# A change to a kernel

A Trainium2 kernel in raw Bass. Each change is traced through the code before it is run; then its result is given, and at the end why.

## The inputs

From the reference program:

~~~python
kernel_name = 'mk_gnn_ffn_d1_gnn_r32_45f451'
~~~

The reference program's inputs, by name, type and shape:

~~~text
x: float32 [3125, 256]
src: int32 [50000]
dst: int32 [50000]
edge_weight: float32 [50000]
L0_gnn_W1: float32 [256, 256]
L0_gnn_b1: float32 [256]
L0_gnn_W2: float32 [256, 256]
L0_gnn_b2: float32 [256]
L0_gnn_eps: float32 [1]
L0_gnn_offset: float32 [256]
L0_gnn_scale: float32 [256]
L0_ffn_Wr: float32 [256, 8]
L0_ffn_br: float32 [8]
L0_ffn_ln_g: float32 [8, 256]
L0_ffn_ln_b: float32 [8, 256]
L0_ffn_W1: float32 [8, 256, 1024]
L0_ffn_b1: float32 [8, 1024]
L0_ffn_W2: float32 [8, 1024, 256]
L0_ffn_b2: float32 [8, 256]
~~~

## The kernel

This version passes the check below. Parts that the changes do not touch are left out, as marked.

~~~python
from contextlib import ExitStack
import numpy as np
import concourse.bass as bass
from concourse import mybir
ALU = mybir.AluOpType
ACT = mybir.ActivationFunctionType
AX_X = mybir.AxisListType.X
F32 = mybir.dt.float32
F16 = mybir.dt.float16
BF16 = mybir.dt.bfloat16
I32 = mybir.dt.int32
U32 = mybir.dt.uint32
P = 128
def moe_gnn_program(nc, x, src, dst, edge_weight, gW1, gb1, gW2, gb2, geps, goffset, gscale,
                    Wr, br, ln_g, ln_b, W1, b1, W2, b2, sum_d):
    N, D = x.shape
    E = src.shape[0]
    NE, _, H = W1.shape
    KC, HC = D // P, H // P
    NT = (N + P - 1) // P
    LAST = N - (NT - 1) * P
    NB = NT
# ... lines 23 to 44 stand in the diff
    FT = (N * KTOP + NE * (P - 1)) // P
    XR = 4
    FT += -FT % XR
    WSCALE = 32.0
    WE = 2 * KC * H
    assert WE == 2 * HC * D
    PREP2 = 3
# ... lines 52 to 58 stand in the diff
        def sb(name, shape, dt):
            return ctx.enter_context(nc.sbuf_tensor(name, shape, dt))
        def sem(name):
            return ctx.enter_context(nc.semaphore(name))
        bank = [ctx.enter_context(nc.psum_tensor(f"bank{i}", [P, 512], F32)) for i in range(8)]
        Wall = sb("Wall", [P, 2 * NE * WE], F16)
        RA = sb("RA", [P, (NT + 1) * D], F32)
        RB = sb("RB", [P, NT * D], F32)
# ... lines 67 to 69 left out
        def f32view(t, at, n):
            return t[:, 2 * at:2 * (at + n)].bitcast(F32)
        def w2_part(e, a, part):
            pieces = Wall[:, W2BASE + e * WE + a * 2 * H:W2BASE + e * WE + (a + 1) * 2 * H]
# ... lines 74 to 81 stand in the diff
        at = w2f + PREP2 * WE // 2
# ... lines 83 to 88 left out
        at = 0
# ... lines 90 to 94 left out
        for k in range(3):
            spread_d.append(f32view(Wall, at, RG * NB)[0:NB, :].rearrange("p (t b) -> p t b", b=NB))
# ... lines 97 to 116 stand in the diff
        pos_i, pos_j = (f32view(Wall, at + k * P, P).bitcast(I32) for k in range(1, 3))
        at += 3 * P
        blk_h = f32view(Wall, at, (EC + 1) // 2).bitcast(F16)[:, 0:EC]
# ... lines 120 to 149 stand in the diff
        for q in range(2):
# ... lines 151 to 160 left out
        aggT, h1T, xT = ([rec_all[:, (2 * k + q) * D:(2 * k + q + 1) * D] for q in range(2)] for k in range(3))
# ... lines 162 to 168 stand in the diff
        iota_h = sb("iota_h", [P, 256], F16)
        tile_at = sb("tile_at", [P, NT], F32)
        part_i = sb("part_i", [P, 1], F32)
# ... lines 172 to 178 stand in the diff
        b1T = sb("b1T", [P, NE * HC], F32)
# ... lines 180 to 186 left out
        eps1 = sb("eps1", [P, 1], F32)
# ... lines 188 to 190 left out
        rstd = sb("rstd", [P, NT], F32)
        nmr = sb("nmr", [P, NT], F32)
# ... lines 193 to 199 stand in the diff
        at += 96
        room_i, room_f = small[:, at:at + 33].bitcast(I32), small[:, at + 34:at + 67]
# ... lines 202 to 208 stand in the diff
        rt = gbuf[:, :, :].rearrange("p a d -> p (a d)")
# ... lines 210 to 214 left out
        topv = rslice(3, 2 * NT).rearrange("p (k t) -> p k t", k=2)
# ... lines 216 to 221 stand in the diff
        r_posf = rslice(2, RC)
# ... lines 223 to 236 left out
        code_row = sem("code_row")
        steps_ready = sem("steps_ready")
        spread_built = sem("spread_built")
# ... lines 240 to 245 stand in the diff
        stats_done = sem("stats_done")
# ... lines 247 to 254 left out
        act_step = sem("act_step")
        pool_step = sem("pool_step")
        xl_scaled = sem("xl_scaled")
        xl_done = sem("xl_done")
        eps_ready = sem("eps_ready")
        acc_set = sem("acc_set")
        xl_stored = sem("xl_stored")
# ... lines 262 to 268 left out
        bias_mm = sem("bias_mm")
        payload_set = sem("payload_set")
        hot_built = sem("hot_built")
        words_built = sem("words_built")
        sort_built = sem("sort_built")
        sort_mm = sem("sort_mm")
        recs_taken = sem("recs_taken")
        gathered = [sem(f"gathered{j}") for j in range(RING)]
        sw_built = sem("sw_built")
        agg_mm = sem("agg_mm")
        agg_added = sem("agg_added")
# ... lines 280 to 285 left out
        t_out = sem("t_out")
# ... lines 287 to 320 left out
        block = ctx.enter_context(nc.Block())
        FULL = (NT - 1) * P
        STORES = 16 * 2 * (NT // G + 1)
        def groups(c):
            return (CH[c] + RG - 1) // RG
# ... lines 326 to 341 stand in the diff
        def _(sp):
# ... lines 343 to 345 left out
            for a, t in ((src, e_key), (dst, e_idx), (edge_weight, ew)):
                sp.dma_start(t[0:EREST, EFULL:EC], a[EFULL * P:E].rearrange("(p c) -> p c", c=1)).then_inc(edges_in, 16)
# ... lines 348 to 364 left out
            for g in range(NT // G):
# ... lines 366 to 374 stand in the diff
                    sp.dma_start(rows[N:N + P, h * P:(h + 1) * P], zrow).then_inc(spare_zeroed, 16)
            sp.wait_ge(xl_stored, 16 * (NT // G + 1))
            sp.wait_ge(acc_set, NT // G)
# ... lines 378 to 381 left out
            sp.dma_start(x1[:, 0:XEARLY, :], x[0:XEARLY * P, :].rearrange("(t p) d -> p t d", p=P)).then_inc(x_early, 16)
# ... lines 383 to 423 left out
        def _(pool):
            steps = [0]
            def link(ins):
                steps[0] += 1
                ins.then_inc(pool_step, 1)
                pool.wait_ge(pool_step, steps[0])
# ... lines 430 to 447 left out
            link(pool.affine_select(out=upto[:, :], in_=upto[:, :], compare_op=ALU.is_ge, fill=0.0, base=0,
# ... lines 449 to 477 stand in the diff
                pool.wait_ge(recs_taken, c + 1)
# ... lines 479 to 487 stand in the diff
            for g in range(NT // G):
# ... lines 489 to 491 left out
                rows = x1[:, G * g:G * (g + 1), :]
# ... lines 493 to 523 left out
        def _(pe):
# ... lines 525 to 537 left out
            def starts_of_blocks(c):
                pe.wait_ge(totals_ready, c + 1)
                mm(ranks[0:NB, 160:161], above[0:NB, 0:NB], incl[:, CH[c] - 1:CH[c]], start=True, stop=True).then_inc(block_starts, 1)
            def ends_of_pairs(c):
                pe.wait_ge(pairs_ready, c + 1)
# ... lines 543 to 549 stand in the diff
                w = len(cols) * NB
# ... lines 551 to 567 left out
                if 0 <= i - at["place"] < groups(c):
                    places(c, i - at["place"])
            def sort_step(c, k):
                n, s = T0[c] + k, (T0[c] + k) % SR
# ... lines 572 to 607 stand in the diff
                if j:
                    pe.wait_ge(w_done, j)
                for hc in range(HC // 2):
                    for kc in range(KC):
                        w = kc * H + (HC // 2 * a + hc) * P
# ... lines 613 to 639 stand in the diff
                        ln_b_product(CONV_AT[i + 1])
            pe.wait_ge(agg_added, STEPS)
# ... lines 642 to 762 left out
        def _(act):
            act.nop().then_inc(gelu_done, 4)
# ... lines 765 to 794 stand in the diff
                               scale=biasT[:, 64 + KC * e + a:65 + KC * e + a]).then_inc(w_hi, 1)
            def w2_high(e, a, load):
                act.wait_ge(staged, 16 * (load + 1))
# ... lines 798 to 808 stand in the diff
            for n in range(-2, NT + 2 * G + 3):
                t = n + 2
                if 0 <= t < NT:
# ... lines 812 to 818 stand in the diff
                    if t >= 2:
                        act.wait_ge(lg_mm, t - 1)
                    act.activation(xT[t % 2], bank[5 + t % 2][:, 0:D], ACT.Copy).then_inc(r_out, 1)
# ... lines 822 to 882 left out
        def _(dve):
            steps = [0]
            def link(ins):
                steps[0] += 1
                ins.then_inc(dve_step, 1)
                dve.wait_ge(dve_step, steps[0])
# ... lines 889 to 909 left out
            def bases(c):
# ... lines 911 to 922 left out
                link(dve.scalar_tensor_tensor(out=pairs_n, in0=last_n, scalar=1.0, in1=first_n, op0=ALU.add, op1=ALU.subtract))
# ... lines 924 to 948 stand in the diff
                n, w = sum(groups(j) for j in range(c)) + k, len(cols)
# ... lines 950 to 955 left out
            def take_places(c, k):
# ... lines 957 to 959 left out
                dve.tensor_reduce(pos_f[:, cols[0]:cols[-1] + 1], bank[4 + n % 2][:, 0:w * NB].rearrange("p (t b) -> p t b", b=NB),
                                  AX_X, ALU.max).then_inc(place_taken, 1)
            def lanes(c):
                C, c0 = CH[c], T0[c]
# ... lines 964 to 972 stand in the diff
                    column_hots(c, i)
# ... lines 974 to 981 left out
                if 0 <= i - at["spread"] < groups(c):
                    spread(c, i - at["spread"])
                if 0 <= i - at["take"] < groups(c):
# ... lines 985 to 1000 left out
            def coefficients(nth, lo, hi):
                dve.wait_ge(root_done, nth)
                refine(rstd[:, lo:hi], lnt[:, 2, lo:hi], lnt[:, 1, lo:hi])
                link(dve.scalar_tensor_tensor(out=nmr[:, lo:hi], in0=lnt[:, 0, lo:hi], scalar=-0.5, in1=rstd[:, lo:hi],
# ... lines 1005 to 1023 stand in the diff
                    spread(0, k)
                take_places(0, k)
            lanes(0)
            for h, (lo, hi) in enumerate(((0, 2 * G), (2 * G, NT))):
                for t in range(lo, hi):
                    if t % G == 0:
                        dve.wait_ge(x_group[t // G], 32 if t // G == NT // G - 1 else 16)
                    dve.bn_stats(stats[:, t, :], x_in[:, t, :]).then_inc(stats_done, 1)
                dve.wait_ge(stats_done, hi)
# ... lines 1033 to 1097 stand in the diff
                dve.scalar_tensor_tensor(out=Wall[:, e * WE + (KC + a) * H:e * WE + (KC + a + 1) * H],
# ... lines 1099 to 1103 left out
                dve.tensor_tensor(b1T[:, at:at + HC // 2], biasT[:, at:at + HC // 2],
                                  bank[7][:, 0:HC // 2], ALU.add).then_inc(w_done, 1)
            def w2_low(e, a, n):
                dve.wait_ge(w_hi, n + 1)
                dve.scalar_tensor_tensor(out=w2_part(e, a, 1), in0=w2_staged(a), scalar=WSCALE, in1=w2_part(e, a, 0),
                                         op0=ALU.mult, op1=ALU.subtract).then_inc(w_done, 1)
            def late(j):
                w2_low(LATE[j // 2], j % 2, len(CONV) + j)
# ... lines 1112 to 1118 stand in the diff
                    if c + 2 < NCH:
                        rank_part(c + 2, i - 2)
                    if c + 1 < NCH:
# ... lines 1122 to 1132 stand in the diff
                            w1_low(CONV_AT[i])
# ... lines 1134 to 1334 left out
~~~

## The check

Each version is built for the chip and then run in the instruction-level simulator with its race detector on. The run must end, and the outputs must be finite and agree with the reference within bounds. A version can fail by a data race, a semaphore race, a deadlock, NaN or inf, wrong values, a read of memory that it has not written, or a refusal by the build. The simulator fills memory that was never written with NaN and refuses most reads of bytes that still belong to an earlier tile.

## Change 1, to the kernel above

~~~diff
--- before.py
+++ after.py
@@ -23,22 +23,25 @@
     EC = (E + P - 1) // P
     EFULL = E // P
     EREST = E - EFULL * P
-    CH = (72, 96, 110, EC - 278)
+    CH = (79, 104, 104, EC - 287)
     NCH = len(CH)
     T0 = [sum(CH[:c]) for c in range(NCH)]
-    SN = [(C + NB - 1 + 1) // 2 * 2 for C in CH]
+    SN = [-(-(C + NB - 1) // 4) * 4 for C in CH]
     SB = [sum(SN[:c]) for c in range(NCH)]
     STEPS = sum(SN)
     CMAX = max(CH) + max(CH) % 2
-    assert CMAX <= P
+    assert max(SN) <= P
     RG = 20
     RING = 32
-    LEAD = 3
+    LEAD = 6
+    SWR = 8
+    LAG = 4
     SR = 8
-    BASE = NB + 1
-    KMID = NT // 2 + 1
-    KOFF = KMID * P
-    BIG = 32768.0
+    PACK = 4
+    KOFF = (NT // 2 + 1) * P
+    BIG = float(1 << 20)
+    SHIFT = 14
+    XSCALE = 1024.0
     KTOP = 2
     LN_EPS, GNN_EPS = 1e-5, 1e-10
     RC = KTOP * NT
@@ -52,7 +55,7 @@
     LATE = (4, 5, 6, 7, 3)
     G = 5
     assert NT % G == 0
-    xl_d = nc.dram_tensor("xl_d", (N, D), F32, kind="Internal").ap()
+    xl_d = nc.dram_tensor("xl_d", (N, 2 * D), F16, kind="Internal").ap()
     xn_d = nc.dram_tensor("xn_d", (N + P, D), F32, kind="Internal").ap()
     biasrow_d = nc.dram_tensor("biasrow_d", (3, (NE + 1) * D), BF16, kind="Internal").ap()
     with ExitStack() as ctx:
@@ -74,8 +77,8 @@
             return pieces.rearrange("p (c two d) -> p c two d", two=2, d=D)[:, :, part, :]
         w2f = W2BASE // 2
         x_in = f32view(Wall, w2f, NT * D).rearrange("p (t d) -> p t d", d=D)
-        xl = f32view(Wall, w2f + NT * D, NT * D).rearrange("p (t d) -> p t d", d=D)
-        ring = f32view(Wall, 2 * w2f - RING * D, RING * D)
+        x_parts = f32view(Wall, w2f + NT * D, NT * D).bitcast(F16).rearrange("p (t d) -> p t d", d=2 * D)
+        ring = f32view(Wall, 2 * w2f - RING * D, RING * D).bitcast(F16)
         acc = RA[:, :].rearrange("p (t d) -> p t d", d=D)
         h2, xn = acc, acc
         x1 = RB[:, :].rearrange("p (t d) -> p t d", d=D)
@@ -97,20 +100,14 @@
             at += RG * NB
         incl, base = (f32view(Wall, at + k * P, P)[0:NB, :] for k in range(2))
         at += 2 * P
-        PAY = 5
+        PAY = 4
         epay = f32view(Wall, at, EC * PAY).rearrange("p (c k) -> p c k", k=PAY)
         e16 = f32view(Wall, at, EC * PAY).bitcast(F16).rearrange("p (c k two) -> p c k two", k=PAY, two=2)
-        eb16 = f32view(Wall, at, EC * PAY).bitcast(BF16).rearrange("p (c k two) -> p c k two", k=PAY, two=2)
-        nwords, wwords = e16[:, :, 2, :], eb16[:, :, 3, :]
         at += EC * PAY
         lo_hot = f32view(Wall, at, SR * P // 2).bitcast(F16).rearrange("p (s n) -> p s n", s=SR)
         at += SR * P // 2
-        lo_node = f32view(Wall, at, SR * P).rearrange("p (s n) -> p s n", s=SR)
-        at += SR * P
-        lo_wt = f32view(Wall, at, SR * P).rearrange("p (s n) -> p s n", s=SR)
-        at += SR * P
-        lo_rest = f32view(Wall, at, SR * P // 2).bitcast(BF16).rearrange("p (s n) -> p s n", s=SR)
-        at += SR * P // 2
+        lo_word = f32view(Wall, at, SR * 2 * P).rearrange("p (s k n) -> p s k n", s=SR, k=2)
+        at += SR * 2 * P
         hi16 = f32view(Wall, at, SR * P // 2).bitcast(F16).rearrange("p (s n) -> p s n", s=SR)
         at += SR * P // 2
         pos_f = f32view(Wall, at, P)
@@ -120,30 +117,46 @@
         at += (EC + 1) // 2
         blk_i = f32view(Wall, at, EC).bitcast(I32)
         at += EC
-        k_up = f32view(Wall, at, EC)
+        off_zero = f32view(Wall, at, EC)
         at += EC
+        w_s = f32view(Wall, at, EC)
+        at += EC
+        idx_s, idx_t = (f32view(Wall, at + k * P, P) for k in range(2))
+        tile_hot = [f32view(Wall, at + k * P, P) for k in range(2, 4)]
+        at += 4 * P
         sel = f32view(Wall, at, P).bitcast(F16)[0:NB, :]
         at += P
         after = f32view(Wall, at, P).bitcast(F16)[0:NB, :]
         at += P
-        row25 = f32view(Wall, at, 256)[0:1, :]
-        at += 256
-        step_v = f32view(Wall, at, 256)[0:1, :]
-        at += 256
+        row_b, row_t = (f32view(Wall, at + k * P, P)[0:1, :] for k in range(2))
+        row_i = f32view(Wall, at + 2 * P, P)[0:1, :].bitcast(I32)
+        at += 3 * P
         small25 = f32view(Wall, at, 64)[0:NB, :]
         at += 64
         assert at <= w2f
-        rank_s, rank_e, first_n, last_n, pairs_n, some_n, ends_n, starts_n, delta_n, code_n, down_n = (
-            small25[:, k:k + 1] for k in range(11))
+        rank_s, first_n, last_n, pairs_n, some_n, ends_n, starts_n, delta_n, shift_n, down_n = (
+            small25[:, k:k + 1] for k in range(10))
         first_i, last_i = (small25[:, k:k + 1].bitcast(I32) for k in range(12, 14))
-        code_h = small25[:, 14:15].bitcast(F16)[:, 0:1]
+        down_h, delta_h = (small25[:, k:k + 1].bitcast(F16)[:, 0:1] for k in range(14, 16))
+        tile_col = f32view(Wall, at, 1)
+        w_max = f32view(Wall, at + 1, 2)
+        w_top = f32view(Wall, at + 3, 1)[0:1, :]
+        w_exp = f32view(Wall, at + 4, 2).bitcast(I32)
+        at += 8
+        assert at <= w2f
         rec_all = gbuf[:, :, :].rearrange("p a d -> p (a d)")
         rec_i = rec_all[:, 0:EC].bitcast(I32)
-        rec_f = rec_all[:, EC:3 * EC].rearrange("p (c k) -> p c k", k=2)
-        assert 3 * EC + STEPS // 2 <= 8 * D
-        step_tab = rec_all[0:1, 3 * EC:3 * EC + STEPS // 2].bitcast(I32)
-        iota_c = RB[:, NT * D - BASE * P // 2:NT * D].bitcast(F16)
-        XEARLY = (NT * D - BASE * P // 2) // D
+        rec_key, rec_w, rec_r = (rec_all[:, EC + k * STEPS:EC + (k + 1) * STEPS] for k in range(3))
+        at = EC + 3 * STEPS
+        at += at % 2
+        above_big = rec_all[:, at:at + P // 2].bitcast(BF16)
+        iota_k = rec_all[:, at + P // 2:at + P].bitcast(F16)
+        assert at + P <= 8 * D
+        SWF = SWR * 2 * P // 2
+        TABF = STEPS // PACK
+        XEARLY = (NT * D - SWF - 2 * TABF) // D
+        Sw = RB[:, NT * D - SWF:NT * D].bitcast(F16).rearrange("p (s k n) -> p s k n", s=SWR, k=2)
+        blk_tab, slot_tab = (RB[0:1, NT * D - SWF - k * TABF:NT * D - SWF - (k - 1) * TABF].bitcast(I32) for k in (1, 2))
         xs = [RA[:, q * D:(q + 1) * D] for q in range(XR)]
         at = XR * D
         xhi, xlo, hhi, hlo, h32, ysb = [], [], [], [], [], []
@@ -162,7 +175,6 @@
         ident = sb("ident", [P, P], F32)
         ones = sb("ones", [P, P], F32)
         above = sb("above", [P, P], F32)
-        above_big = sb("above_big", [P, P], F16)
         upto = sb("upto", [32, 32], F32)
         iota_i = RA[:, 0:256].bitcast(I32)
         iota_f = sb("iota_f", [P, P], F32)
@@ -172,7 +184,9 @@
         zero_h = sb("zero_h", [P, 256], F16)
         one_h = sb("one_h", [P, 1], F16)
         one_b = sb("one_b", [3, P], BF16)
-        Sw = sb("Sw", [P, 4, P], F32)
+        w_scale = sb("w_scale", [P, 1], F32)
+        w_back = sb("w_back", [P, 1], F32)
+        small = sb("small", [P, 4 * P], F32)
         exp_tab = sb("exp_tab", [1, FT // XR], I32)
         exp_row = sb("exp_row", [1, FT + XR + FT // XR], F32)
         biasT = sb("biasT", [P, P], F32)
@@ -193,7 +207,6 @@
         mean1 = sb("mean1", [P, NT], F32)
         warm = sb("warm", [P, 1], F32)
         ends = sb("ends", [P, 1], F32)
-        small = Sw[:, :, :].rearrange("p s n -> p (s n)")
         stats = small[:, 0:NT * 6].rearrange("p (t s) -> p t s", s=6)
         at = NT * 6
         cnt, cprev, first = (small[:, at + 32 * k:at + 32 * (k + 1)] for k in range(3))
@@ -202,7 +215,6 @@
         at += 68
         past = small[0:32, at:at + P].bitcast(F16)
         assert at + P <= 4 * P
-        gate = sb("gate", [P, 2, NT], F32)
         rows_in = stage[:, 0:P]
         e_key, e_idx = (stage[:, (k + 1) * 400:(k + 1) * 400 + EC].bitcast(I32) for k in range(2))
         ew = stage[:, 1200:1200 + EC]
@@ -216,6 +228,7 @@
         topi = rslice(4, 2 * NT).rearrange("p (k t) -> p k t", k=2)
         r_ok = rslice(5, NT)
         r_e = rslice(6, NT)
+        gate = rt[:, 900:900 + 2 * NT].rearrange("p (k t) -> p k t", k=2)
         r_oh = rt[:, 1400:1400 + NE * RC // 2].bitcast(F16)
         r_cum = rt[:, 1600:1600 + NE * RC // 2].bitcast(F16)
         r_pos = rt[:, 0:NE * RC]
@@ -240,6 +253,18 @@
         place_mm = sem("place_mm")
         place_taken = sem("place_taken")
         eps_in = sem("eps_in")
+        x_read = sem("x_read")
+        w_peak = sem("w_peak")
+        w_rows = sem("w_rows")
+        w_tops = sem("w_tops")
+        scale_ready = sem("scale_ready")
+        scale_mm = sem("scale_mm")
+        hi_rows = sem("hi_rows")
+        sw_hi = sem("sw_hi")
+        idx_out = sem("idx_out")
+        idx_turned = sem("idx_turned")
+        idx_back = sem("idx_back")
+        idx_mm = sem("idx_mm")
         x1_cleared = sem("x1_cleared")
         x_early = sem("x_early")
         x_late = sem("x_late")
@@ -326,16 +351,18 @@
         def group_cols(c, k):
             return range(k * RG, min((k + 1) * RG, CH[c]))
         def sort_tick(c, k):
-            return 1 + k * (CH[c] - 9) // CH[c + 1]
+            return 1 + k * (CH[c] - 14) // CH[c + 1]
+        def records_tick(c):
+            return sort_tick(c, CH[c + 1] - 1) + LAG + 2
         def rank_ticks(c):
             n = groups(c)
             return dict(total=n + 2, start=n + 4, base=n + 6, ends=n + 8, codes=n + 10, row=n + 12, table=n + 14,
-                        spread=n + 7, place=n + 9, take=n + 10, words=n + 15 if n < 4 else 2 * n + 11)
+                        spread=n + 11, place=n + 13, take=n + 14, words=2 * n + 15)
         CONV = [(e, k, a) for e in range(NE) for k in range(2 if e < PREP2 else 1) for a in range(2)]
         CONV_LOAD = {}
         for e, k, a in CONV:
             CONV_LOAD.setdefault((e, k), len(CONV_LOAD))
-        CONV_AT = {4 + 6 * j: j for j in range(len(CONV))}
+        CONV_AT = {4 + 11 * j // 2: j for j in range(len(CONV))}
         assert max(CONV_AT) < SN[-1]
         LATE_AT = {2 + 4 * j: j for j in range(2 * (len(LATE) - 1))}
         @block.sync
@@ -366,9 +393,9 @@
                 sp.wait_ge(xl_done, G * (g + 1))
                 full = G - 1 if g == NT // G - 1 else G
                 at = g * G * P
-                sp.dma_start(xl_d[at:at + full * P, :].rearrange("(t p) d -> p t d", p=P), xl[:, G * g:G * g + full, :]
+                sp.dma_start(xl_d[at:at + full * P, :].rearrange("(t p) d -> p t d", p=P), x_parts[:, G * g:G * g + full, :]
                              ).then_inc(xl_stored, 16)
-            sp.dma_start(xl_d[FULL:N, :], xl[0:LAST, NT - 1, :]).then_inc(xl_stored, 16)
+            sp.dma_start(xl_d[FULL:N, :], x_parts[0:LAST, NT - 1, :]).then_inc(xl_stored, 16)
             zrow = zero_h[:, :].bitcast(F32)
             for rows in (xn_d, sum_d):
                 for h in range(KC):
@@ -449,29 +476,27 @@
                                     pattern=[[1, 32]], channel_multiplier=-1))
             link(pool.tensor_scalar(above_big[:, :], ident[:, :], BIG, None, ALU.mult))
             link(pool.tensor_tensor(above_big[:, :], above_big[:, :], above[:, :], ALU.add))
+            link(pool.tensor_scalar(iota_k[:, :], iota_h[:, 0:P], float(P), None, ALU.add))
             link(pool.iota(iota_i[:, 0:1], [[1, 1]], base=0, channel_multiplier=1))
             link(pool.tensor_copy(part_i[:, :], iota_i[:, 0:1]))
             link(pool.tensor_scalar(down_n, part_i[0:NB, :], -1.0, float(NB), ALU.mult, ALU.add))
-            link(pool.tensor_copy(row25[:, 1:256], iota_h[0:1, 0:255]))
-            link(pool.tensor_scalar(row25[:, 1:256], row25[:, 1:256], float(BASE), float(NB), ALU.mult, ALU.add))
+            link(pool.tensor_copy(down_h, down_n))
             pool.memset(zero_h[:, :], 0.0)
             link(pool.memset(rows_in, 0.0))
             pool.nop().then_inc(const_done, 1)
-            ramp = RB[:, 0:KOFF].bitcast(I32)
-            link(pool.iota(ramp, [[1, KOFF]], base=-KOFF, channel_multiplier=0))
-            link(pool.tensor_copy(iota_c[:, 0:KOFF], ramp))
-            link(pool.iota(ramp, [[1, KOFF]], base=P, channel_multiplier=0))
-            link(pool.tensor_copy(iota_c[:, KOFF:BASE * P], ramp[:, 0:BASE * P - KOFF]))
             link(pool.iota(iota_i[:, 0:NT], [[1, NT]], base=0, channel_multiplier=0))
             pool.tensor_scalar(tile_at[:, :], iota_i[:, 0:NT], float(P), None, ALU.mult)
             pool.tensor_scalar(spare[:, :], part_i[:, :], float(N + 1), None, ALU.add)
             link(pool.memset(one_b[:, :], 1.0))
             pool.nop().then_inc(const_done, 1)
+            for t in range(NT):
+                pool.wait_ge(hi_rows, t + 1)
+                pool.tensor_tensor(x_parts[:, t, D:2 * D], x_in[:, t, :], x_parts[:, t, 0:D], ALU.subtract).then_inc(xl_done, 1)
             pool.wait_ge(eps_ready, 1)
             for g in range(NT // G):
-                pool.wait_ge(xl_done, G * (g + 1))
                 rows = slice(G * g, G * (g + 1))
-                pool.tensor_scalar(acc[:, rows, :], xl[:, rows, :], eps1[:, 0:1], None, ALU.mult).then_inc(acc_set, 1)
+                pool.tensor_tensor(acc[:, rows, :], x_in[:, rows, :],
+                                   eps1[:, 0:1].rearrange("p (a b) -> p a b", a=1).to_broadcast([P, G, D]), ALU.mult).then_inc(acc_set, 1)
             pool.wait_ge(acc_set, NT // G)
             pool.wait_ge(xl_stored, 16 * (NT // G + 1))
             for c in range(NCH):
@@ -479,9 +504,10 @@
                 for t in range(T0[c], T0[c] + CH[c]):
                     if t >= RING:
                         of = max(k for k in range(NCH) if T0[k] <= t - RING)
-                        pool.wait_ge(agg_mm, SB[of] + min(t - RING - T0[of] + NB - 1, SN[of] - 1) + 1)
+                        k = t - RING - T0[of]
+                        pool.wait_ge(agg_mm, SB[of] + (SN[of] if k == CH[of] - 1 else k + NB))
                     pool.indirect_dma_start(
-                        out=ring[:, t % RING * D:(t % RING + 1) * D], out_offset=None, in_=xl_d,
+                        out=ring[:, t % RING * 2 * D:(t % RING + 1) * 2 * D], out_offset=None, in_=xl_d,
                         in_offset=bass.IndirectOffsetOnAxis(ap=rec_i[:, t:t + 1].bitcast(U32), axis=0),
                     ).then_inc(gathered[t % RING], 16)
             pool.wait_ge(mlp_in, 80)
@@ -543,7 +569,9 @@
                 mm(ranks[0:NB, 164:165], upto[0:NB, 0:NB], pairs_n, start=True, stop=True).then_inc(pair_ends, 1)
             def row_of_codes(c):
                 pe.wait_ge(codes_ready, c + 1)
-                mm(ranks[0:1, 192:192 + SN[c]], code_h, sel[:, 0:SN[c]], start=True, stop=True).then_inc(code_row, 1)
+                mm(ranks[0:1, 192:192 + SN[c]], down_h, sel[:, 0:SN[c]], start=True, stop=True)
+                mm(ranks[0:1, 320:320 + SN[c]], delta_h, sel[:, 0:SN[c]], start=True, stop=True)
+                mm(ranks[0:SN[c], 450:451], sel[:, 0:SN[c]], delta_h, start=True, stop=True).then_inc(code_row, 1)
             def places(c, k):
                 n = sum(groups(j) for j in range(c)) + k
                 cols = group_cols(c, k)
@@ -572,36 +600,43 @@
                 pe.wait_ge(sort_built, n + 1)
                 pe.wait_ge(words_built, n + 1)
                 if c and k == 0:
-                    pe.wait_ge(recs_taken, c)
+                    pe.wait_ge(idx_out, c)
                 if k == 0:
                     for j in range(PAY):
-                        mm(bank[j // 4][:, j % 4 * P:j % 4 * P + CH[c]], zero_h[:, 0:P], zero_h[:, 0:CH[c]],
+                        mm(bank[0][:, j * P:j * P + SN[c]], zero_h[:, 0:P], zero_h[:, 0:SN[c]],
                            start=True, stop=False, skip_group_check=True)
-                node = lo_node[:, s, :].bitcast(F16).rearrange("p (n two) -> p n two", two=2)
-                wt = lo_wt[:, s, :].bitcast(BF16).rearrange("p (n two) -> p n two", two=2)
-                for j, left in enumerate((node[:, :, 1], node[:, :, 0], wt[:, :, 1], wt[:, :, 0], lo_rest[:, s, :])):
-                    m = mm(bank[j // 4][:, j % 4 * P:j % 4 * P + CH[c]], left, hi16[:, s, 0:CH[c]],
+                for j in range(PAY):
+                    half = lo_word[:, s, j // 2, :].bitcast(F16).rearrange("p (n two) -> p n two", two=2)[:, :, 1 - j % 2]
+                    m = mm(bank[0][:, j * P:j * P + SN[c]], half, hi16[:, s, 0:SN[c]],
                            start=False, stop=k == CH[c] - 1, skip_group_check=True)
                 m.then_inc(sort_mm, 1)
+            def turn_indices(c):
+                pe.wait_ge(idx_out, c + 1)
+                nc.tensor.transpose(misc[0:SN[c], 0:P], idx_s[:, 0:SN[c]], ident[:, :]).then_inc(idx_turned, 1)
+            def indices_by_tile(c):
+                pe.wait_ge(idx_back, c + 1)
+                mm(misc[:, P:P + CH[c]], idx_t[0:SN[c], :], tile_hot[c % 2][0:SN[c], 0:CH[c]], start=True, stop=True).then_inc(idx_mm, 1)
             words = {}
             def ring_slot(c, i):
-                if i % 2 == 0:
-                    pe.wait_ge(steps_ready, c + 1)
-                    h = (SB[c] + i) // 2
-                    words[h] = pe.value_load(step_tab[0:1, h:h + 1], min_val=0, max_val=(BASE * CH[c]) ** 2 - 1)
-                word = words[(SB[c] + i) // 2]
-                tile = (word // BASE) % CH[c] if i % 2 == 0 else word // (BASE * CH[c] * BASE)
-                return (tile + T0[c]) % RING * D
+                h, k = divmod(SB[c] + i, PACK)
+                if k == 0:
+                    if i == 0:
+                        pe.wait_ge(steps_ready, c + 1)
+                    words[h] = pe.value_load(slot_tab[0:1, h:h + 1], min_val=0, max_val=RING ** PACK - 1)
+                return (words[h] // RING ** k) % RING * (2 * D)
             def agg_step(c, i):
                 n = SB[c] + i
                 at = pe.snap(ring_slot(c, i))
                 pe.wait_ge(sw_built, n + 1)
-                if n >= 2:
-                    pe.wait_ge(agg_added, n - 1)
+                if n >= 3:
+                    pe.wait_ge(agg_added, n - 2)
                 if i < CH[c]:
                     t = T0[c] + i
                     pe.wait_ge(gathered[t % RING], 16 * (t // RING + 1))
-                mm(bank[2 + n % 2][:, 0:D], Sw[:, n % 4, :], ring[:, bass.ds(at, D)], start=True, stop=True).then_inc(agg_mm, 1)
+                o = bank[1 + n % 3][:, 0:D]
+                mm(o, Sw[:, n % SWR, 0, :], ring[:, bass.ds(at, D)], start=True, stop=False)
+                mm(o, Sw[:, n % SWR, 1, :], ring[:, bass.ds(at, D)], start=False, stop=False)
+                mm(o, Sw[:, n % SWR, 0, :], ring[:, bass.ds(at + D, D)], start=False, stop=True).then_inc(agg_mm, 1)
             def ln_b_product(j):
                 e, k, a = CONV[j]
                 pe.wait_ge(staged, 16 * (CONV_LOAD[e, k] + 1))
@@ -613,27 +648,38 @@
                         m = mm(misc[:, hc:hc + 1], stage[:, w:w + P],
                                biasT[:, 80 + KC * e + kc:81 + KC * e + kc], start=kc == 0, stop=kc == KC - 1)
                 m.then_inc(b1_mm, 1)
-            at = rank_ticks(0)
             for k in range(groups(0)):
                 column_counts(0, k)
             starts_of_blocks(0)
+            pe.wait_ge(w_peak, 1)
+            mm(misc[0:1, 0:P], w_max[:, 0:1], ident[:, :], start=True, stop=True).then_inc(w_rows, 1)
             ends_of_pairs(0)
+            pe.wait_ge(w_tops, 1)
+            mm(misc[:, 200:201], ones[0:1, :], w_top, start=True, stop=True).then_inc(scale_mm, 1)
             row_of_codes(0)
             for k in range(groups(0)):
                 places(0, k)
             pe.wait_ge(small_in, 96)
+            pe.wait_ge(scale_ready, 1)
             nc.tensor.transpose(misc[:, 0:P], rows_in, ident[:, :]).then_inc(bias_mm, 1)
             for i in range(CH[0]):
                 sort_step(0, i)
                 rank_part(1, i)
+            pe.wait_ge(bias_mm, 2)
+            turn_indices(0)
+            indices_by_tile(0)
             for c in range(NCH):
                 k = 0
                 for i in range(SN[c]):
                     agg_step(c, i)
                     if c + 1 < NCH:
-                        while k < CH[c + 1] and sort_tick(c, k) <= i:
+                        while k < CH[c + 1] and sort_tick(c, k) + LAG <= i:
                             sort_step(c + 1, k)
                             k += 1
+                        if i == records_tick(c) + 1:
+                            turn_indices(c + 1)
+                        if i == records_tick(c) + 3:
+                            indices_by_tile(c + 1)
                     if c + 2 < NCH:
                         rank_part(c + 2, i - 2)
                     if c + 1 == NCH and i + 1 in CONV_AT and CONV[CONV_AT[i + 1]][1] == 0:
@@ -765,30 +811,44 @@
             def root(nth, lo, hi):
                 act.wait_ge(var_ready, nth)
                 act.activation(rstd[:, lo:hi], lnt[:, 2, lo:hi], ACT.Sqrt).then_inc(root_done, 1)
-            act.wait_ge(eps_in, 16)
-            act.activation(eps1[:, :], eps1[:, :], ACT.Copy, bias=1.0).then_inc(eps_ready, 1)
             root(1, 0, 2 * G)
             root(2, 2 * G, NT)
             for t in range(NT):
                 if t in (0, 2 * G):
                     act.wait_ge(xl_scaled, 1 if t == 0 else 2)
-                act.activation(xl[:, t, :], x_in[:, t, :], ACT.Identity, bias=nmr[:, t:t + 1], scale=rstd[:, t:t + 1]
-                               ).then_inc(xl_done, 1)
+                act.activation(x_parts[:, t, 0:D], x_in[:, t, :], ACT.Identity, bias=nmr[:, t:t + 1], scale=rstd[:, t:t + 1]
+                               ).then_inc(x_read, 1)
+                act.wait_ge(x_read, t + 1)
+                act.activation(x_in[:, t, :], x_in[:, t, :], ACT.Identity, bias=nmr[:, t:t + 1], scale=rstd[:, t:t + 1]
+                               ).then_inc(hi_rows, 1)
+            act.wait_ge(eps_in, 16)
+            act.wait_ge(scale_ready, 1)
+            act.activation(eps1[:, :], eps1[:, :], ACT.Copy, bias=1.0).then_inc(act_step, 1)
+            act.wait_ge(act_step, 1)
+            act.activation(eps1[:, :], eps1[:, :], ACT.Copy, scale=w_scale[:, 0:1]).then_inc(eps_ready, 1)
             def words(n):
                 s = n % SR
                 act.wait_ge(hot_built, n + 1)
-                last = act.activation(lo_node[:, s, :], lo_hot[:, s, :], ACT.Copy, scale=epay[:, n, 2:3])
-                if n >= CH[0] or n % 2 == 0:
-                    last = act.activation(lo_rest[:, s, :], lo_hot[:, s, :], ACT.Copy, scale=epay[:, n, 4:5])
-                last = act.activation(lo_wt[:, s, :], lo_hot[:, s, :], ACT.Copy, scale=epay[:, n, 3:4])
+                for k in range(2):
+                    last = act.activation(lo_word[:, s, k, :], lo_hot[:, s, :], ACT.Copy, scale=epay[:, n, 2 + k:3 + k])
                 last.then_inc(words_built, 1)
+            def sw_low(n):
+                act.wait_ge(sw_hi, n + 1)
+                act.activation(Sw[:, n % SWR, 1, :], Sw[:, n % SWR, 0, :], ACT.Copy, scale=rec_r[:, n:n + 1]).then_inc(sw_built, 1)
             for n in range(CH[0]):
                 words(n)
                 if n == 8:
                     act.wait_ge(bias_mm, 1)
                     act.activation(biasT[:, :], bank[7][:, 0:P], ACT.Copy).then_inc(bias_mm, 1)
-            for n in range(CH[0], EC):
-                words(n)
+            for n in range(LEAD):
+                sw_low(n)
+            for c in range(NCH - 1):
+                k = 0
+                for i in range(SN[c]):
+                    while k < CH[c + 1] and sort_tick(c, k) <= i:
+                        words(T0[c + 1] + k)
+                        k += 1
+                    sw_low(SB[c] + i + LEAD)
             def w1_high(e, a, load):
                 act.wait_ge(staged, 16 * (load + 1))
                 act.activation(Wall[:, e * WE + a * H:e * WE + (a + 1) * H], stage[:, a * H:(a + 1) * H], ACT.Copy,
@@ -798,11 +858,15 @@
                 act.activation(w2_part(e, a, 0), w2_staged(a), ACT.Copy, scale=WSCALE).then_inc(w_hi, 1)
             act.wait_ge(g_scaled, 1)
             act.wait_ge(recs_taken, NCH)
-            for e, k, a in CONV:
-                if k == 0:
-                    w1_high(e, a, CONV_LOAD[e, k])
-                else:
-                    w2_high(e, a, CONV_LOAD[e, k])
+            for i in range(SN[-1]):
+                if SB[-1] + i + LEAD < STEPS:
+                    sw_low(SB[-1] + i + LEAD)
+                if i in CONV_AT:
+                    e, k, a = CONV[CONV_AT[i]]
+                    if k == 0:
+                        w1_high(e, a, CONV_LOAD[e, k])
+                    else:
+                        w2_high(e, a, CONV_LOAD[e, k])
             def late(j):
                 w2_high(LATE[j // 2], j % 2, len(CONV_LOAD) + j // 2)
             act.wait_ge(agg_added, STEPS)
@@ -812,7 +876,7 @@
                     act.wait_ge(t_mm, t + 1)
                     if t >= 2:
                         act.wait_ge(h1_mm, t - 1)
-                    act.activation(aggT[t % 2], bank[t % 2][:, 0:D], ACT.Copy).then_inc(t_out, 1)
+                    act.activation(aggT[t % 2], bank[t % 2][:, 0:D], ACT.Copy, scale=w_back[:, 0:1]).then_inc(t_out, 1)
                 t = n - 2 * G - 3
                 if 0 <= t < NT:
                     act.wait_ge(r_mm, t + 1)
@@ -924,25 +988,39 @@
                 link(dve.tensor_tensor(pairs_n, pairs_n, some_n, ALU.mult))
                 dve.nop().then_inc(pairs_ready, 1)
             def codes(c):
-                S = SN[c]
+                C, S = CH[c], SN[c]
                 dve.wait_ge(pair_ends, c + 1)
                 link(dve.tensor_copy(ends_n, ranks[0:NB, 164:165]))
                 link(dve.tensor_tensor(starts_n, ends_n, pairs_n, ALU.subtract))
                 link(dve.tensor_tensor(delta_n, starts_n, first_n, ALU.subtract))
-                link(dve.scalar_tensor_tensor(out=code_n, in0=delta_n, scalar=float(BASE), in1=down_n, op0=ALU.mult, op1=ALU.add))
-                link(dve.tensor_copy(code_h, code_n))
+                link(dve.tensor_copy(delta_h, delta_n))
+                link(dve.tensor_scalar(shift_n, delta_n, float(1 << SHIFT), None, ALU.mult))
+                link(dve.tensor_scalar(base[:, 0:C], base[:, 0:C], shift_n, None, ALU.add))
                 link(dve.tensor_scalar(after[:, 0:S], iota_h[0:NB, 0:S], starts_n, None, ALU.is_ge))
                 link(dve.scalar_tensor_tensor(out=sel[:, 0:S], in0=iota_h[0:NB, 0:S], scalar=ends_n, in1=after[:, 0:S],
                                               op0=ALU.is_lt, op1=ALU.mult))
                 dve.nop().then_inc(codes_ready, 1)
+            def pack(row, table, radix):
+                four = row.rearrange("p (h k) -> p h k", k=PACK)
+                for k in range(PACK - 2, -1, -1):
+                    link(dve.scalar_tensor_tensor(out=table if k == 0 else four[:, :, k], in0=four[:, :, k + 1],
+                                                  scalar=float(radix), in1=four[:, :, k], op0=ALU.mult, op1=ALU.add))
             def step_table(c):
-                S = SN[c]
+                C, S = CH[c], SN[c]
+                h = slice(SB[c] // PACK, (SB[c] + S) // PACK)
                 dve.wait_ge(code_row, c + 1)
-                link(dve.tensor_tensor(step_v[:, 0:S], row25[:, 1:1 + S], ranks[0:1, 192:192 + S], ALU.subtract))
-                link(dve.tensor_scalar(step_v[:, 0:S], step_v[:, 0:S], float(NB + BASE * (CH[c] - 1)), None, ALU.min))
-                two = step_v[:, 0:S].rearrange("p (h k) -> p h k", k=2)
-                link(dve.scalar_tensor_tensor(out=step_tab[:, SB[c] // 2:(SB[c] + S) // 2], in0=two[:, :, 1],
-                                              scalar=float(BASE * CH[c]), in1=two[:, :, 0], op0=ALU.mult, op1=ALU.add))
+                link(dve.tensor_scalar(row_b[:, 0:S], ranks[0:1, 192:192 + S], -1.0, float(NB), ALU.mult, ALU.add))
+                link(dve.scalar_tensor_tensor(out=row_t[:, 0:S], in0=ranks[0:1, 320:320 + S], scalar=-1.0, in1=iota_h[0:1, 0:S],
+                                              op0=ALU.mult, op1=ALU.add))
+                link(dve.tensor_tensor(tile_col[0:S, :], part_i[0:S, :], ranks[0:S, 450:451], ALU.subtract))
+                link(dve.tensor_scalar(row_i[:, 0:S], row_t[:, 0:S], float(C - 1), float(T0[c]), ALU.min, ALU.add))
+                link(dve.tensor_scalar(row_i[:, 0:S], row_i[:, 0:S], RING - 1, None, ALU.bitwise_and))
+                link(dve.tensor_copy(row_t[:, 0:S], row_i[:, 0:S]))
+                pack(row_b[:, 0:S], blk_tab[:, h], 32)
+                pack(row_t[:, 0:S], slot_tab[:, h], RING)
+                if c >= 2:
+                    dve.wait_ge(idx_mm, c - 1)
+                link(dve.tensor_scalar(tile_hot[c % 2][0:S, 0:C], iota_f[0:S, 0:C], tile_col[0:S, :], None, ALU.is_equal))
                 dve.nop().then_inc(steps_ready, 1)
             def spread(c, k):
                 cols = group_cols(c, k)
@@ -964,9 +1042,10 @@
                 dve.wait_ge(place_taken, sum(groups(j) for j in range(c + 1)))
                 link(dve.tensor_scalar(pos_i[:, 0:C], pos_f[:, 0:C], -BIG, None, ALU.add))
                 link(dve.tensor_scalar(pos_j[:, 0:C], pos_i[:, 0:C], P - 1, None, ALU.bitwise_and))
-                link(dve.tensor_scalar(pos_i[:, 0:C], pos_i[:, 0:C], 7, None, ALU.arith_shift_right))
                 link(dve.tensor_copy(epay[:, c0:c0 + C, 0], pos_j[:, 0:C]))
-                link(dve.tensor_copy(epay[:, c0:c0 + C, 1], pos_i[:, 0:C]))
+                link(dve.tensor_scalar(pos_j[:, 0:C], pos_i[:, 0:C], 7, P - 1, ALU.arith_shift_right, ALU.bitwise_and))
+                link(dve.tensor_scalar(pos_i[:, 0:C], pos_i[:, 0:C], SHIFT, None, ALU.arith_shift_right))
+                link(dve.tensor_tensor(epay[:, c0:c0 + C, 1], pos_j[:, 0:C], pos_i[:, 0:C], ALU.add))
             def rank_part(c, i):
                 at = rank_ticks(c)
                 if 0 <= i < groups(c):
@@ -1005,19 +1084,36 @@
                                               op0=ALU.mult, op1=ALU.mult))
             for k in range(groups(0)):
                 column_hots(0, k)
-            link(dve.tensor_scalar(k_up, e_key, float(KOFF), float(P), ALU.is_ge, ALU.mult))
-            link(dve.scalar_tensor_tensor(out=nwords[:, :, 1], in0=e_key, scalar=-float(KOFF), in1=k_up, op0=ALU.add, op1=ALU.add))
-            link(dve.tensor_scalar(nwords[:, :, 0], e_idx, -float(KOFF), None, ALU.add))
+            dve.tensor_reduce(w_max[:, 0:1], ew, AX_X, ALU.max)
+            link(dve.tensor_reduce(w_max[:, 1:2], ew, AX_X, ALU.min))
+            link(dve.scalar_tensor_tensor(out=w_max[:, 0:1], in0=w_max[:, 1:2], scalar=-1.0, in1=w_max[:, 0:1],
+                                          op0=ALU.mult, op1=ALU.max))
+            dve.nop().then_inc(w_peak, 1)
+            link(dve.tensor_scalar(blk_i, e_key, P - 1, None, ALU.bitwise_and))
+            link(dve.tensor_scalar(e16[:, :, 2, 1], blk_i, float(P), None, ALU.add))
             totals(0)
-            link(dve.tensor_copy(wwords[:, :, 1], ew))
+            dve.wait_ge(w_rows, 1)
+            link(dve.tensor_reduce(w_top, bank[7][0:1, 0:P], AX_X, ALU.max))
+            link(dve.tensor_scalar(w_top, w_top, 1e-20, None, ALU.max))
+            dve.nop().then_inc(w_tops, 1)
+            link(dve.tensor_scalar(off_zero, e_idx, float(KOFF), float(P), ALU.is_ge, ALU.mult))
+            link(dve.scalar_tensor_tensor(out=e16[:, :, 3, 1], in0=e_idx, scalar=-float(KOFF), in1=off_zero, op0=ALU.add, op1=ALU.add))
             bases(0)
-            link(dve.tensor_tensor(ew, ew, wwords[:, :, 1], ALU.subtract))
+            dve.wait_ge(scale_mm, 1)
+            link(dve.tensor_copy(w_max[:, 0:1], bank[7][:, 200:201]))
+            link(dve.tensor_scalar(w_exp[:, 0:1], w_max[:, 0:1].bitcast(I32), 23, 255, ALU.arith_shift_right, ALU.bitwise_and))
+            link(dve.tensor_scalar(w_exp[:, 1:2], w_exp[:, 0:1], -1.0, 268.0, ALU.mult, ALU.add))
+            link(dve.tensor_scalar(w_scale[:, :].bitcast(I32), w_exp[:, 1:2], 23, None, ALU.logical_shift_left))
+            link(dve.tensor_scalar(w_exp[:, 0:1], w_exp[:, 0:1], -14.0 - 10.0, None, ALU.add))
+            link(dve.tensor_scalar(w_back[:, :].bitcast(I32), w_exp[:, 0:1], 23, None, ALU.logical_shift_left))
+            dve.nop().then_inc(scale_ready, 1)
+            link(dve.tensor_scalar(w_s, ew, w_scale[:, 0:1], None, ALU.mult))
+            link(dve.tensor_copy(e16[:, :, 2, 0], w_s))
+            codes(0)
+            link(dve.tensor_tensor(e16[:, :, 3, 0], w_s, e16[:, :, 2, 0], ALU.subtract))
+            dve.nop().then_inc(payload_set, 1)
             for k in range(min(groups(0), 3)):
                 spread(0, k)
-            link(dve.tensor_copy(wwords[:, :, 0], ew))
-            codes(0)
-            link(dve.tensor_tensor(epay[:, :, 4], ew, wwords[:, :, 0], ALU.subtract))
-            dve.nop().then_inc(payload_set, 1)
             step_table(0)
             for k in range(groups(0)):
                 if k >= 3:
@@ -1033,65 +1129,72 @@
                 moments(lo, hi)
                 link(dve.tensor_scalar(lnt[:, 2, lo:hi], lnt[:, 2, lo:hi], LN_EPS, None, ALU.add))
                 dve.nop().then_inc(var_ready, 1)
+            def scaled_coefficients(nth, lo, hi):
+                coefficients(nth, lo, hi)
+                link(dve.tensor_scalar(rstd[:, lo:hi], rstd[:, lo:hi], XSCALE, None, ALU.mult))
+                link(dve.tensor_scalar(nmr[:, lo:hi], nmr[:, lo:hi], XSCALE, None, ALU.mult))
+                dve.nop().then_inc(xl_scaled, 1)
             def sort_build(n):
                 s, c = n % SR, max(k for k in range(NCH) if T0[k] <= n)
                 if n >= SR:
                     dve.wait_ge(sort_mm, n - SR + 1)
-                lane, tile = epay[:, n, 0:1], epay[:, n, 1:2]
-                dve.tensor_scalar(lo_hot[:, s, :], iota_h[:, 0:P], lane, None, ALU.is_equal).then_inc(hot_built, 1)
-                if c == 0 and n % 2:
-                    dve.tensor_scalar(lo_rest[:, s, :], iota_h[:, 0:P], lane, epay[:, n, 4:5], ALU.is_equal, ALU.mult)
-                dve.tensor_scalar(hi16[:, s, 0:CH[c]], iota_h[:, 0:CH[c]], tile, None, ALU.is_equal).then_inc(sort_built, 1)
+                dve.tensor_scalar(lo_hot[:, s, :], iota_h[:, 0:P], epay[:, n, 0:1], None, ALU.is_equal).then_inc(hot_built, 1)
+                dve.tensor_scalar(hi16[:, s, 0:SN[c]], iota_h[:, 0:SN[c]], epay[:, n, 1:2], None, ALU.is_equal).then_inc(sort_built, 1)
             def records(c):
+                S, at = SN[c], slice(SB[c], SB[c] + SN[c])
+                dve.wait_ge(sort_mm, T0[c] + CH[c])
+                node, high, index, low = (bank[0][:, j * P:j * P + S] for j in range(PAY))
+                if c:
+                    dve.wait_ge(idx_turned, c)
+                dve.tensor_copy(idx_s[:, 0:S], index)
+                dve.tensor_copy(rec_w[:, at], high)
+                dve.tensor_copy(rec_key[:, at], node)
+                link(dve.tensor_copy(pos_f[:, 0:S], low))
+                dve.nop().then_inc(idx_out, 1)
+                link(dve.scalar_tensor_tensor(out=rec_r[:, at], in0=rec_w[:, at], scalar=0.0, in1=rec_w[:, at],
+                                              op0=ALU.is_equal, op1=ALU.add))
+                link(dve.reciprocal(rec_r[:, at], rec_r[:, at]))
+                link(dve.tensor_tensor(rec_r[:, at], rec_r[:, at], pos_f[:, 0:S], ALU.mult))
+            def indices_back(c):
+                dve.wait_ge(idx_turned, c + 1)
+                dve.wait_ge(steps_ready, c + 1)
+                link(dve.tensor_copy(idx_t[0:SN[c], :], bank[7][0:SN[c], 0:P]))
+                dve.nop().then_inc(idx_back, 1)
+            def indices(c):
                 C, c0 = CH[c], T0[c]
-                dve.wait_ge(sort_mm, c0 + C)
-                piece = [bank[j // 4][:, j % 4 * P:j % 4 * P + C] for j in range(PAY)]
-                dve.tensor_scalar(rec_i[:, c0:c0 + C], piece[1], float(KOFF), None, ALU.add)
-                dve.tensor_copy(rec_f[:, c0:c0 + C, 0], piece[0])
-                link(dve.tensor_copy(pos_f[:, 0:C], piece[4]))
-                link(dve.tensor_tensor(pos_f[:, 0:C], pos_f[:, 0:C], piece[3], ALU.add))
-                link(dve.tensor_tensor(rec_f[:, c0:c0 + C, 1], pos_f[:, 0:C], piece[2], ALU.add))
+                dve.wait_ge(idx_mm, c + 1)
+                link(dve.tensor_scalar(pos_f[:, 0:C], bank[7][:, P:P + C], 0.0, -float(P), ALU.is_gt, ALU.mult))
+                link(dve.scalar_tensor_tensor(out=rec_i[:, c0:c0 + C], in0=bank[7][:, P:P + C], scalar=float(KOFF), in1=pos_f[:, 0:C],
+                                              op0=ALU.add, op1=ALU.add))
                 dve.nop().then_inc(recs_taken, 1)
             for n in range(CH[0]):
                 if n == 1:
-                    coefficients(1, 0, 2 * G)
-                    dve.nop().then_inc(xl_scaled, 1)
+                    scaled_coefficients(1, 0, 2 * G)
                 if n == 3:
-                    coefficients(2, 2 * G, NT)
-                    dve.nop().then_inc(xl_scaled, 1)
+                    scaled_coefficients(2, 2 * G, NT)
                 rank_part(1, n)
                 sort_build(n)
             records(0)
+            indices_back(0)
+            indices(0)
             words = {}
-            def step_word(c, i):
-                h = (SB[c] + i) // 2
+            def block_of(n):
+                h, k = divmod(n, PACK)
                 if h not in words:
-                    words[h] = dve.value_load(step_tab[0:1, h:h + 1], min_val=0, max_val=(BASE * CH[c]) ** 2 - 1)
-                return words[h]
-            def block_of(c, i):
-                word = step_word(c, i)
-                return word % BASE if i % 2 == 0 else (word // (BASE * CH[c])) % BASE
-            def tile_of(c, i):
-                word = step_word(c, i)
-                return (word // BASE) % CH[c] if i % 2 == 0 else word // (BASE * CH[c] * BASE)
-            def chunk_of(n):
-                return max(k for k in range(NCH) if SB[k] <= n)
-            def sw_build(n):
-                c = chunk_of(n)
-                i = n - SB[c]
-                if n >= 4:
-                    dve.wait_ge(agg_mm, n - 3)
-                t = tile_of(c, i)
-                r = [rec_f[:, bass.ds(t + T0[c], 1), k] for k in range(2)]
-                dve.tensor_scalar(Sw[:, n % 4, :], iota_c[:, bass.ds(block_of(c, i) * P, P)], r[0], r[1],
-                                  ALU.is_equal, ALU.mult).then_inc(sw_built, 1)
+                    words[h] = dve.value_load(blk_tab[0:1, h:h + 1], min_val=0, max_val=32 ** PACK - 1)
+                return nc.s_assert_within((words[h] // 32 ** k) % 32, min_val=0, max_val=NT,
+                                          skip_runtime_bounds_check_because="a step's block is one of NT or the one after them")
+            def sw_high(n):
+                if n >= SWR:
+                    dve.wait_ge(agg_mm, n - SWR + 1)
+                dve.tensor_scalar(Sw[:, n % SWR, 0, :], iota_k[:, :], rec_key[:, n:n + 1], rec_w[:, n:n + 1],
+                                  ALU.is_equal, ALU.mult).then_inc(sw_hi, 1)
             def agg_add(n):
-                c = chunk_of(n)
                 dve.wait_ge(agg_mm, n + 1)
                 if n:
                     dve.wait_ge(agg_added, n)
-                a = RA[:, bass.ds(block_of(c, n - SB[c]) * D, D)]
-                dve.tensor_tensor(a, a, bank[2 + n % 2][:, 0:D], ALU.add).then_inc(agg_added, 1)
+                a = RA[:, bass.ds(block_of(n) * D, D)]
+                dve.tensor_tensor(a, a, bank[1 + n % 3][:, 0:D], ALU.add).then_inc(agg_added, 1)
             def w1_low(j):
                 e, _, a = CONV[j]
                 dve.wait_ge(w_hi, j + 1)
@@ -1112,7 +1215,7 @@
             dve.wait_ge(acc_set, NT // G)
             link(dve.memset(RA[:, NT * D:], 0.0))
             for n in range(LEAD):
-                sw_build(n)
+                sw_high(n)
             for c in range(NCH):
                 k = 0
                 for i in range(SN[c]):
@@ -1122,11 +1225,15 @@
                         while k < CH[c + 1] and sort_tick(c, k) <= i:
                             sort_build(T0[c + 1] + k)
                             k += 1
-                        if i == sort_tick(c, CH[c + 1] - 1) + 3:
+                        if i == records_tick(c):
                             records(c + 1)
+                        if i == records_tick(c) + 2:
+                            indices_back(c + 1)
+                        if i == records_tick(c) + 4:
+                            indices(c + 1)
+                    if SB[c] + i + LEAD < STEPS:
+                        sw_high(SB[c] + i + LEAD)
                     agg_add(SB[c] + i)
-                    if SB[c] + i + LEAD < STEPS:
-                        sw_build(SB[c] + i + LEAD)
                     if c + 1 == NCH and i in CONV_AT:
                         e, k2, a = CONV[CONV_AT[i]]
                         if k2 == 0:
~~~

### Trace

1. The diff, in order.
- Constants: new CH and SN (padded to 4), LEAD 6, SWR 8, LAG 4, PACK 4, BIG 2^20, SHIFT 14, XSCALE 1024.
- xl_d, x_parts and ring become F16 hi|lo rows of 2D.
- Payload drops from 5 to 4 halves. New scratch: off_zero, w_s, idx_s, idx_t, tile_hot, row_b/t/i, w_max.
- gbuf holds rec_key/rec_w/rec_r, above_big (BF16) and iota_k. RB's tail holds Sw, blk_tab and slot_tab; small is its own tensor, gate moves into rt.
- New semaphores for scale, halves and index turn. Ticks change.
- Pool makes the low halves and acc. PE makes two rows and a column of codes, four sort products in bank 0, index turning in bank 7, and three products per step in banks 1-3.
- ACT gains sw_low and row splitting, and undoes the scale in t_out. DVE gains packing, scale, records/indices and sw_high.

2. Sizes. The numbers fit N near 3200, D=256 and EC=391 (an assumption). Then CH=(79,104,104,104), SN=(104,128,128,128), STEPS=488. `EC + 3*STEPS`=1855, evened to 1856, plus 128 = 1984 ≤ 2048. TABF=122, SWF=1024, XEARLY=(6400-1024-244)//256=20, so early x rows end at 5120, below slot_tab at 5132. Standalone tensors change by under 1 KiB in total. Each table word holds four values in 32^4=2^20, exact in fp32; every SB is a multiple of 4.

3. Does the new position code decode? `base` gains delta*2^14; delta ≤ 24 gives 393216 plus under 13312, below 2^20. With BIG the sum stays below 2^24, so fp32 is exact. BIG and 1 are exact in BF16. A BF16 operand beside an F16 one is the mixture the removed `wt` product also used. lanes() yields pos&127 and tile+delta, which is the step. Padding edges without a block would give a negative code; their keys are set in left-out lines.

4. Do packed words survive ACT's multiply? Key halves are 128..255. Index halves are idx-1664, plus 128 when nonnegative, never zero, at most about 1663 and exact in F16. The high halves make normal fp32 words, neither denormal nor NaN. `1 - j % 2` selects key, w_hi, index, w_lo, matching `node, high, index, low`.

5. Can an index be summed twice? Several steps share a boundary tile, but each lane fills exactly one, so tile_hot sums one nonzero value. Pad steps have s ≥ pairs ≥ C, and no iota entry below C matches. Decoding adds 1664 and subtracts 128 for positives; an empty lane gets row 1664, in bounds.

6. Bank 0: columns j*128..j*128+SN fit in 512. The four `start=True` zero products clear bits of earlier columns; the first nonstarting product overwrites the zeros, sets bits, and later ones add. The Trainium skill's PSUM page supports this: start clears bits, not data. PE reuses the bank only after `idx_out`, which follows the linked fourth copy.

7. Bank 7: w_rows, then DVE reads and signals w_tops, then column 200, then DVE copies before scale_ready, on which the bias transpose waits. ACT reads it and raises bias_mm to 2, on which turn_indices(0) depends. indices_back reads before idx_back; the next turn waits for an idx_out that DVE issues after indices(c). No cross-engine access there is open.

8. Startup order. DVE signals w_peak, does totals, waits w_rows, does bases, waits scale_mm. PE does starts, w_rows, ends_of_pairs, scale_mm, row_of_codes. ends_of_pairs needs pairs_ready from bases, which DVE reaches once w_rows is met. No cycle.

9. Scale: exponent e gives w_scale biased 268-e, so the largest |w| is in 2^14..2^15, inside F16. The powers 141-e, +10 and e-151 sum to zero. eps1 is multiplied by w_scale and x_in already carries 1024, so acc agrees. Normalized rows times 1024 are at most about 16384.

10. Rows: ACT writes x_parts high, waits x_read, rewrites x_in, signals hi_rows. Pool waits t+1, subtracts, signals xl_done; SP stores at 5(g+1). ACT's high half precedes hi_rows, so the store is ordered after both. Ring overwrites wait for xl_stored and, on Pool itself, acc_set.

11. Steps: n=0..5 are primed. sw_high(n) waits agg_mm n-7 for slot n%8; ACT waits sw_hi n+1, then raises sw_built; PE waits n+1. Since ACT waited on DVE, both halves are ordered. Bank 1+n%3 waits agg_added n-2, hence step n-3 was consumed. rec_r for a pad is low divided by 1, finite.

12. Ring: for t=32, k=0, the wait is agg_mm ≥ 25, below step 32. For t=110, tile 78 is last of chunk 0, the wait is 104, and its own chunk step is 135. Pad steps clamp to that last tile, covered by SN. Slot offset is at most 15872, plus 2D = 16384, the ring width.

13. Sort interleave, c=0: tick(103)=65, records at 71, turn 72, back 73, index product 74, indices 75, all under 104. Eight sort slots span 8*65/104=5 ticks; PE runs four later, one tick before reuse. agg_step(72) needs agg_added 71, already present when DVE stands at 71. Step 74 needs 73, reached before DVE waits at 75. For c=2, the last tick is 100 of 128.

14. Does pos_f collide? rank_part(c+2) finishes lanes at tick 27, or i=29, before 71. tile_hot[c%2] waits idx_mm c-1, covering chunk c-2. spread at n+11 follows codes at n+10, so base is shifted before reading.

15. Last chunk on ACT: sw_low(i+6) precedes each conversion. The last conversion tick is 4+11*21//2=119, under 128 for 22 conversions. g_scaled now also gates sw_low; its increment is left out, but DVE's w1_low already needed it early in this chunk, and six steps are prepared before it.

16. RB's tail is read by PE until the last product, and the late x load must follow; the x1_cleared wait is left out. gate at rt[900:950] overlaps h1T, as r_pos overlaps aggT; routing lines are left out.

17. No printed line yields a fault. The riskiest new access is PE reading Sw high and low written by different engines, closed by sw_low's `act.wait_ge(sw_hi, n + 1)` and PE's `sw_built` wait. Residual risk lies in pad keys, gate lifetime and the late x load. The forecast is a pass.

Verdict before the run: it passes the check (chance of passing: 70 in 100).

### Result

The version passed the check. It also gave the right result on a Trainium2 chip.

## Why change 1 passed

A near version failed with a data race:

~~~text
RaceCondition: Single-core race (core 0)
READ(Wall) without proper synchronization with prior op WRITE(Wall) that updates gathered14 to 64, but this READ only waited on gathered14 >= 48. The prior op is SDMA packets on SWDGE queue 0 (qPoolDynamic) engines 0,1,2,3,4,5,6,7,8,9,10,11,12,13,14,15 (#110 on engine 0).
Prior Instruction I-688 :  PL DMACopy out=[dt.float16@Wall_set+56320:[[65536, 128], [1, 512]]] in=[dt.float16@xl_d_set:[[512, 3125], [1, 512]], dt.uint32@gbuf_set+110:[[2048, 128], [1, 1]], R[Pool_last_index_686]] queue=qPoolDynamic mode=Copy oob_is_err=True cce_op=AluOpType.bypass single_packet=False ant_dge_precooked=False  update:S[gathered14]+=16
[cut]
~~~

From that version to this one:

~~~diff
--- before.py
+++ after.py
@@ -505,5 +505,6 @@
                     if t >= RING:
                         of = max(k for k in range(NCH) if T0[k] <= t - RING)
-                        pool.wait_ge(agg_mm, SB[of] + min(t - RING - T0[of] + NB - 1, SN[of] - 1) + 1)
+                        k = t - RING - T0[of]
+                        pool.wait_ge(agg_mm, SB[of] + (SN[of] if k == CH[of] - 1 else k + NB))
                     pool.indirect_dma_start(
                         out=ring[:, t % RING * 2 * D:(t % RING + 1) * 2 * D], out_offset=None, in_=xl_d,
~~~

The easiest place to break was reuse of a ring slot by Pool's gathers. The printed shapes give NB=25, so chunk 0 has 79+24=103 possible steps, padded by `SN = [-(-(C + NB - 1) // 4) * 4 ...]` to 104. Step 103 builds a product too. `step_table` clamps its tile to `float(C - 1)`, so it reads tile 78, slot 78 % 32 = 14.

Gather t=110 overwrites slot 14. The near version waited for `min(78 + 24, 103) + 1` = 103 products, which leaves step 103 unordered. The message fits: I-688 uses index column 110, starts at element 56320, and raises gathered14 to 64. The racing read waited only for 48 = 16*(78//32+1). That read is likely PE's step 103; the cut message does not name it.

The new line waits for `SN[of]`, 104, when k is the chunk's last tile. Other tiles are last read at step k+24, so k+NB suffices.

The old formula was safe in the kernel before the change: 72, 96 and 110 plus 24 are already even, so those chunks had no pad step. The rule comes from the code and the message: a slot may be refilled only after every product that reads it, pads included.

The trace in hindsight. The forecast was right. Step 12 decided it: for t=110 it found tile 78 and a wait of 104, and saw that pad steps clamp to the last tile. Step 17 nevertheless named the Sw halves as the riskiest access.

Step 13 is false twice: "agg_step(72) needs agg_added 71" and "Step 74 needs 73". The guard is `pe.wait_ge(agg_added, n - 2)`, so the values are 70 and 72; its conclusion stands.

Steps 3, 15 and 16 left pad keys, `g_scaled`, the late x load and gate lifetime partly on left-out lines. The simulator pass and the right result on the chip show no failure from them in those runs.

To carry over. When a change pads a step count further, recompute for each ring slot the last step that reads it, including clamped pad steps, and compare that with the refill's wait.
